# Causal masking of the row-maximum pass moved from an accumulating TensorE matmul to a fused add-and-max on VectorE

A Trainium2 kernel in raw Bass, reviewed for correctness before it was run.

## The reference

~~~python
import numpy as np
import jax
import jax.numpy as jnp
def _softmax(x, axis=-1):
    return jax.nn.softmax(x, axis=axis)
def _gelu(x):
    return jax.nn.gelu(x, approximate=True)
def _silu(x):
    return jax.nn.silu(x)
def _sigmoid(x):
    return jax.nn.sigmoid(x)
def _layernorm(x, axis=-1, eps=1e-05):
    m = jnp.mean(x, axis=axis, keepdims=True)
    v = jnp.var(x, axis=axis, keepdims=True)
    return (x - m) / jnp.sqrt(v + eps)
def _scatter_add(tgt, idx, src, axis=0):
    return tgt.at[idx].add(src)
def _segment_sum(src, seg, n):
    return jax.ops.segment_sum(src, seg, n)
kernel_name = 'mk_seq_preln_d1_jaxref_r4_0fe826'
def setup_inputs(seed: int=0):
    np.random.seed(seed)
    _w = jnp.asarray
    def _L0_attn_setup():
        import jax, jax.numpy as jnp
        import numpy as np
        N_HEADS = 16
        key = jax.random.key(seed)
        ks = jax.random.split(key, 6)
        B, C, E = (2, 512, 256)
        s = 1.0 / np.sqrt(E)
        return {'x': jax.random.normal(ks[0], (B, C, E), jnp.float32), 'Wq': jax.random.normal(ks[1], (E, E), jnp.float32) * s, 'Wk': jax.random.normal(ks[2], (E, E), jnp.float32) * s, 'Wv': jax.random.normal(ks[3], (E, E), jnp.float32) * s, 'Wo': jax.random.normal(ks[4], (E, E), jnp.float32) * s, 'bo': jnp.zeros((E,), jnp.float32)}
    _L0_attn_in = _L0_attn_setup()
    def _L0_ffn_setup():
        import jax, jax.numpy as jnp
        import numpy as np
        BLOCK_SIZE = 32
        FP6_E2M3_MAX = 7.5
        def _build_fp6_e2m3_grid():
            vals = set()
            for bits in range(64):
                s = bits >> 5 & 1
                e = bits >> 3 & 3
                m = bits & 7
                v = m / 8.0 if e == 0 else (1.0 + m / 8.0) * 2.0 ** (e - 1)
                vals.add(-v if s else v)
            return np.array(sorted(vals), dtype=np.float32)
        _GRID = jnp.asarray(_build_fp6_e2m3_grid())
        def _nearest_on_grid(x, grid):
            idx = jnp.clip(jnp.searchsorted(grid, x), 0, grid.shape[0] - 1)
            idx_lo = jnp.maximum(idx - 1, 0)
            v_hi = grid[idx]
            v_lo = grid[idx_lo]
            return jnp.where(jnp.abs(x - v_lo) <= jnp.abs(x - v_hi), v_lo, v_hi)
        def _mx_quantize(t, eps=1e-30):
            rows, K = t.shape
            blocks = t.reshape(rows, K // BLOCK_SIZE, BLOCK_SIZE)
            scales = jnp.maximum(jnp.max(jnp.abs(blocks), axis=-1) / FP6_E2M3_MAX, eps)
            q = _nearest_on_grid(blocks / scales[..., None], _GRID)
            return (q, scales)
        key = jax.random.key(seed)
        k1, k2, k3 = jax.random.split(key, 3)
        x = jax.random.normal(k1, (8, 2048, 256), dtype=jnp.float32)
        weight = jax.random.normal(k2, (256, 256), dtype=jnp.float32) * 0.02
        bias = jax.random.normal(k3, (256,), dtype=jnp.float32) * 0.02
        return {'x': x, 'weight': weight, 'bias': bias}
    _L0_ffn_in = _L0_ffn_setup()
    _d = {'L0_attn_x': _L0_attn_in['x'], 'L0_attn_Wq': _L0_attn_in['Wq'], 'L0_attn_Wk': _L0_attn_in['Wk'], 'L0_attn_Wv': _L0_attn_in['Wv'], 'L0_attn_Wo': _L0_attn_in['Wo'], 'L0_attn_bo': _L0_attn_in['bo'], 'L0_ffn_weight': _L0_ffn_in['weight'], 'L0_ffn_bias': _L0_ffn_in['bias']}
    _x0 = _d['L0_attn_x']
    _d['L0_attn_x'] = jax.random.normal(jax.random.fold_in(jax.random.key(seed), 1), (4, 2048, 256), dtype=_x0.dtype)
    del _x0
    return _d
def reference(L0_attn_x, L0_attn_Wq, L0_attn_Wk, L0_attn_Wv, L0_attn_Wo, L0_attn_bo, L0_ffn_weight, L0_ffn_bias):
    def _L0_attn_ref(x, Wq, Wk, Wv, Wo, bo):
        import jax, jax.numpy as jnp
        import numpy as np
        N_HEADS = 16
        B, C, E = x.shape
        H = N_HEADS
        D = E // H
        q = (x @ Wq).reshape(B, C, H, D).transpose(0, 2, 1, 3)
        k = (x @ Wk).reshape(B, C, H, D).transpose(0, 2, 1, 3)
        v = (x @ Wv).reshape(B, C, H, D).transpose(0, 2, 1, 3)
        scores = jnp.einsum('bhqd,bhkd->bhqk', q, k)
        causal = jnp.tril(jnp.ones((C, C), dtype=bool))
        scores = jnp.where(causal, scores, -jnp.inf)
        attn = jax.nn.softmax(scores / jnp.sqrt(jnp.float32(E)), axis=-1)
        ctx = jnp.einsum('bhqk,bhkd->bhqd', attn, v)
        ctx = ctx.transpose(0, 2, 1, 3).reshape(B, C, E)
        return ctx @ Wo + bo
    def _L0_ffn_ref(x, weight, bias):
        import jax, jax.numpy as jnp
        import numpy as np
        BLOCK_SIZE = 32
        FP6_E2M3_MAX = 7.5
        def _build_fp6_e2m3_grid():
            vals = set()
            for bits in range(64):
                s = bits >> 5 & 1
                e = bits >> 3 & 3
                m = bits & 7
                v = m / 8.0 if e == 0 else (1.0 + m / 8.0) * 2.0 ** (e - 1)
                vals.add(-v if s else v)
            return np.array(sorted(vals), dtype=np.float32)
        _GRID = jnp.asarray(_build_fp6_e2m3_grid())
        def _nearest_on_grid(x, grid):
            idx = jnp.clip(jnp.searchsorted(grid, x), 0, grid.shape[0] - 1)
            idx_lo = jnp.maximum(idx - 1, 0)
            v_hi = grid[idx]
            v_lo = grid[idx_lo]
            return jnp.where(jnp.abs(x - v_lo) <= jnp.abs(x - v_hi), v_lo, v_hi)
        def _mx_quantize(t, eps=1e-30):
            rows, K = t.shape
            blocks = t.reshape(rows, K // BLOCK_SIZE, BLOCK_SIZE)
            scales = jnp.maximum(jnp.max(jnp.abs(blocks), axis=-1) / FP6_E2M3_MAX, eps)
            q = _nearest_on_grid(blocks / scales[..., None], _GRID)
            return (q, scales)
        batch_shape = x.shape[:-1]
        in_features = x.shape[-1]
        x2 = x.astype(jnp.float32).reshape(-1, in_features)
        w2 = weight.astype(jnp.float32)
        xq, xs = _mx_quantize(x2)
        wq, ws = _mx_quantize(w2)
        xd = (xq * xs[..., None]).reshape(x2.shape)
        wd = (wq * ws[..., None]).reshape(w2.shape)
        out = xd @ wd.T + bias
        return out.reshape(*batch_shape, -1)
    x = L0_attn_x
    x = x + _L0_attn_ref(_layernorm(x, axis=-1), L0_attn_Wq, L0_attn_Wk, L0_attn_Wv, L0_attn_Wo, L0_attn_bo)
    x = x + _L0_ffn_ref(_layernorm(x, axis=-1), L0_ffn_weight, L0_ffn_bias)
    return x
_drawn_inputs = setup_inputs
def setup_inputs(seed=0):
    import zlib
    import numpy as np
    out = dict(_drawn_inputs(seed))
    spreads = {'L0_attn_bo': (0.0, 0.1)}
    factors = {'L0_ffn_bias': 2.938}
    for name, (base, spread) in spreads.items():
        noise = np.random.default_rng([zlib.crc32(name.encode()), seed]).standard_normal(out[name].shape)
        drawn = base * np.exp(spread * noise) if base else spread * noise
        out[name] = jnp.asarray(drawn.astype(out[name].dtype))
    for name, factor in factors.items():
        out[name] = (out[name] * factor).astype(out[name].dtype)
    return out
~~~

## The kernel before

This version passed the check below.

Parts that the change does not touch are left out, as marked.

~~~python
import concourse.bass as bass
from concourse import mybir
from contextlib import ExitStack
F32 = mybir.dt.float32
BF16 = mybir.dt.bfloat16
I32 = mybir.dt.int32
ALU = mybir.AluOpType
ACT = mybir.ActivationFunctionType
AX = mybir.AxisListType
P = 128
B, C, E = 4, 2048, 256
H, D = 16, 16
HG = 4
NG = B * H // HG
CHUNK = 512
NCH = B * C // CHUNK
TILES = CHUNK // P
QC = C // CHUNK
KB = C // P
EH = E // P
LEVELS = 3
ROWS = 6 * D
VW = D + 1
SCALE = 1.0 / float(E) ** 0.5
EPS = 1e-5
MASKED = -1e38
BLOCK = 32
FP6_MAX = 7.5
MIN_SCALE = 1e-30
ROUND = 1.5 * 2.0 ** 20
EXPONENT = 0x7F800000
def key_blocks(qc):
    diagonal, full = [TILES * qc + j for j in range(TILES)], list(range(TILES * qc))
    mixed = []
    for kb in diagonal:
        mixed += [kb] + full[:1]
        full = full[1:]
    return mixed + full
NK = NG * QC
QCS = [k % QC for k in range(NK)]
SIZES = [TILES * (qc + 1) for qc in QCS]
FIRSTS = [sum(SIZES[:k]) for k in range(NK)]
STEPS = [(k, kb) for k in range(NK) for kb in key_blocks(QCS[k])]
NS = len(STEPS)
DIAGONAL = [s for s, (k, kb) in enumerate(STEPS) if kb >= TILES * QCS[k]]
DIAGONAL_NO = {s: n for n, s in enumerate(DIAGONAL)}
GROUP_STEPS = NS // NG
NPROBS = 4
UNITS, UNIT_STEPS = [], []
for k in range(NK):
    for t in range(TILES * QCS[k], TILES * (QCS[k] + 1)):
        for c in range(QCS[k] + 1):
            j = t % TILES
            heads = 1 if c < QCS[k] or j > 1 else 4 // (j + 1)
            UNIT_STEPS.append([len(UNITS) + i for i in range(HG // heads)])
            UNITS += [(k, t, c, i * heads, heads) for i in range(HG // heads)]
UNITS_DONE = [sum(1 for u in UNITS if u[0] <= k) for k in range(NK)]
def unit_width(n):
    k, t, c, first, heads = UNITS[n]
    return CHUNK if c < QCS[k] else (t % TILES + 1) * P
PRO = 19
MAX_LEAD = 21
SLOTS = range(-PRO, NS + 200)
def max_steps_until(p):
    if p < 0:
        return max(0, min(4, 2 * (p + PRO - 10))) + max(0, min(8, 2 * (p + PRO - 13)))
    if p < 7:
        return 12 + (p + 1) * 12 // 7
# ... lines 69 to 71 left out
UNITS_AT = {p: [n for m in range(max_steps_until(p - 1) if p > -PRO else 0, max_steps_until(p))
                for n in UNIT_STEPS[m]] for p in SLOTS}
MAX_DONE = [min(p for p in SLOTS if max_steps_until(p) >= FIRSTS[k] + SIZES[k]) for k in range(NK)]
AT, FILLED = {}, {}
# ... lines 76 to 195 left out
PROJECTED = {}
for n in range(QC):
    PROJECTED[n] = place_project(n, -PRO + 3 * n)
OUT_AT, DONE_AT = {}, {}
for b in range(B):
# ... lines 201 to 205 left out
    for c in range(QC):
# ... lines 207 to 210 left out
        if late(n) and c == 1:
            free = OUT_AT[n - 1] + 4
        OUT_AT[n] = max(ready, free)
        DONE_AT[n] = place_output(n, OUT_AT[n])
for g in range(NG):
    for c in range(QC):
        p = max(GROUP_STEPS * (g - 1) + 2 + 3 * c, -PRO)
        n = QC * (g // QC) + c
        p = max(p, PROJECTED[n] + 1)
        sync(p, "load_rows", g, c)
        sync(max(p, GROUP_STEPS * (g - 1) + 5 + 3 * c), "load_values", g, c)
vector(-PRO + 4, 3.0, "weights", 0)
vector(-PRO + 6, 3.0, "weights", 1)
item(-PRO + 10, 0.5, "turn_weights")
SLOTS = range(-PRO, max(p for kind, p in AT) + 3)
SCORE_BANKS, ACC_BANK, RING_BANKS = [0, 1, 2], 3, [4, 5, 6, 7]
RING = len(RING_BANKS)
ITEM_KINDS = ("turn_max", "turn_acc", "turn_x", "project", "project_v", "turn_weights", "turn_ctx", "attend", "turn_xd",
              "feed")
BY_SCALAR = ("turn_x", "project", "project_v", "turn_max", "turn_ctx", "turn_xd")
def share(things, slot, slots):
    return things[slot * len(things) // slots:(slot + 1) * len(things) // slots]
USES = []
UNIT_USE, ITEM_USE, ITEM_NO = {}, {}, {}
n_scalar = n_vector = 0
for p in SLOTS:
    for n in UNITS_AT.get(p, []):
        UNIT_USE[n] = len(USES)
        USES.append(("unit", n + 1))
    for kind in ITEM_KINDS:
        for which in at(kind, p):
            what = (kind, *which)
            ITEM_USE[what] = len(USES)
            if kind in BY_SCALAR:
                n_scalar += 1
                ITEM_NO[what] = n_scalar
                USES.append(("scalar", n_scalar))
            else:
                n_vector += 1
                ITEM_NO[what] = n_vector
                USES.append(("vector", n_vector))
def out_set(n):
    return n % 2 if late(n) else 0
def before_in_set(n):
    same = [m for m in range(n) if out_set(m) == out_set(n)]
    return (same[-1] if same else None), len(same)
def layer_kernel(nc, x, wq, wk, wv, wo, bo, wf, bf, out):
    qk_scratch = nc.dram_tensor("qk_scratch", [2, LEVELS, E, B * C], BF16, kind="Internal").ap()
    v_scratch = nc.dram_tensor("v_scratch", [B, QC, H // HG, P, TILES * HG * VW], F32, kind="Internal").ap()
    ctx_scratch = nc.dram_tensor("ctx_scratch", [B, QC, H // HG, P, TILES * HG * D], F32, kind="Internal").ap()
    x_dram = x.rearrange("b (n j p) e -> (b n) p j e", p=P, j=TILES)
    out_dram = out.rearrange("b (n j p) e -> (b n) p j e", p=P, j=TILES)
    with ExitStack() as stack:
        def sbuf(name, shape, dt=F32):
            return stack.enter_context(nc.sbuf_tensor(name, [P] + shape, dt))
        def sem(name):
            return stack.enter_context(nc.semaphore(name))
        ident = sbuf("ident", [P])
        identb = sbuf("identb", [P], BF16)
        maskb = sbuf("maskb", [P], BF16)
        zerob = sbuf("zerob", [CHUNK], BF16)
        onesb = sbuf("onesb", [P], BF16)
        half_power = sbuf("half_power", [TILES])
        w_q = sbuf("w_q", [EH, E])
        w_k = sbuf("w_k", [EH, E])
        w_v = sbuf("w_v", [EH, E])
        w_o = sbuf("w_o", [EH, E])
        w_f = sbuf("w_f", [EH, E])
        w_fT = sbuf("w_fT", [EH, E])
        bias_in = [sbuf(f"bias_in{i}", [E]) for i in range(2)]
        bias_part = sbuf("bias_part", [LEVELS, E], BF16)
        bias_sum = sbuf("bias_sum", [E])
        bias_rows = [sbuf(f"bias_rows{i}", [E], BF16) for i in range(2)]
        k_rows = [sbuf(f"k_rows{u}", [HG, C], BF16) for u in range(2)]
        q_rows = [sbuf(f"q_rows{u}", [QC, HG, CHUNK], BF16) for u in range(2)]
        v_in = [sbuf(f"v_in{u}", [KB, HG * VW]) for u in range(2)]
        probs = [sbuf(f"probs{u}", [HG, CHUNK]) for u in range(NPROBS)]
        acc_sb = sbuf("acc_sb", [CHUNK])
        max_parts = [sbuf(f"max_parts{u}", [HG, TILES, QC]) for u in range(2)]
        neg_rest = [sbuf(f"neg_rest{u}", [HG * TILES]) for u in range(2)]
        neg_max = [sbuf(f"neg_max{u}", [LEVELS, HG * TILES], BF16) for u in range(2)]
        max_rows = [sbuf(f"max_rows{u}", [P], BF16) for u in range(2)]
        inv_den = sbuf("inv_den", [TILES, HG])
        ctx_out = [sbuf(f"ctx_out{u}", [TILES, HG, D]) for u in range(2)]
        stats = sbuf("stats", [TILES, 6])
        moments = sbuf("moments", [TILES, 2])
        inv_dev = sbuf("inv_dev", [TILES])
        shop = [sbuf("shop", [2 * TILES * E + 2 * EH * CHUNK + 2 * CHUNK + LEVELS * CHUNK
                              + 2 * H // HG * TILES * HG * VW]),
                sbuf("out_shop", [8 * TILES * E])]
# ... lines 301 to 305 left out
        x_in = [view(0, TILES * E).rearrange("p (j e) -> p j e", j=TILES) for u in range(2)]
        xnT = [view(0, EH * CHUNK).rearrange("p (e n) -> p e n", e=EH) for u in range(2)]
        proj = [view(0, CHUNK) for u in range(2)]
        parts = [view(0, LEVELS * CHUNK // 2).bitcast(BF16).rearrange("p (l n) -> p l n", l=LEVELS) for u in range(2)]
        v_out = [view(0, H // HG * TILES * HG * VW).rearrange("p (g j h d) -> p g j h d", g=H // HG, j=TILES, h=HG)
                 for u in range(2)]
        ctx_in, outT, x_mid, grid_in, shift_hi, shift_lo, odd_sum, grid = ([None] * 2 for i in range(8))
        for w in range(2):
            taken[0] = 0
            s = 1 - w
            ctx_in[w] = view(s, TILES * E).rearrange("p (j e) -> p j e", j=TILES)
            outT[w] = view(s, EH * CHUNK).rearrange("p (e n) -> p e n", e=EH)
            x_mid[w] = view(s, TILES * E).rearrange("p (j e) -> p j e", j=TILES)
            grid_in[w], shift_hi[w], shift_lo[w], odd_sum[w], grid[w] = (view(s, TILES * E) for i in range(5))
        NB = TILES * E // BLOCK
        HALF = TILES * E // 2
# ... lines 322 to 327 left out
        psum = stack.enter_context(nc.psum_tensor("psum", [P, 8, CHUNK], F32))
        bank = [psum[:, i, :] for i in range(8)]
        acc_bank = bank[ACC_BANK]
        def ring_bank(use):
            return bank[RING_BANKS[use % RING]]
        consts_ready = sem("consts_ready")
        const_step = sem("const_step")
        rows_of_ones = sem("rows_of_ones")
# ... lines 336 to 356 left out
        unit_ready = sem("unit_ready")
        unit_used = sem("unit_used")
        max_ready = sem("max_ready")
        neg_ready = sem("neg_ready")
# ... lines 361 to 381 left out
        NW = 5
        N_WEIGHTS = NW * 16 + 2 * LEVELS * 16
# ... lines 384 to 386 left out
        def emptied(eng, use):
            if use >= RING:
                by, count = USES[use - RING]
                if by == "unit":
                    eng.wait_ge(unit_used, count)
                elif by == "scalar":
                    eng.wait_ge(scalar_emptied, count)
                else:
                    eng.wait_ge(vector_emptied, count)
        K_STACK = ((0, 3, 0, 1), (3, 2, 0, 1), (5, 1, 0, 1))
        Q_STACK = ((0, 3, 0, 0), (3, 2, 1, 0), (5, 1, 2, 0))
        @block.sync
        def _(sp):
# ... lines 400 to 420 left out
            def load_rows(g, c):
# ... lines 422 to 424 left out
                if g >= 2:
                    sp.wait_ge(scores_ready, (g - 1) * GROUP_STEPS * HG)
                tokens, head_row = n * CHUNK, (g % QC) * HG * D
                for which, rows, stack_ in ((0, q_rows, Q_STACK), (1, k_rows, K_STACK)):
                    for first, count, part, step in stack_:
                        for r in range(count):
                            src = qk_scratch[which, part + step * r, head_row:head_row + HG * D, tokens:tokens + CHUNK]
                            dst = rows[u][(first + r) * D:(first + r + 1) * D]
                            dst = dst[:, :, c * CHUNK:(c + 1) * CHUNK] if which else dst[:, c, :, :]
                            sp.dma_start(dst, src.rearrange("(h r) n -> r h n", h=HG)).then_inc(kq_loaded[u][c], 16)
            def load_values(g, c):
                u, n = g % 2, QC * (g // QC) + c
# ... lines 437 to 441 left out
            def load_max(k):
                g, qc = divmod(k, QC)
                sp.wait_ge(scalar_emptied, ITEM_NO["turn_max", k])
                for l in range(LEVELS):
                    dst = q_rows[g % 2][ROWS + l:ROWS + l + 1, qc, :, :]
                    sp.dma_start(dst.rearrange("o h (t n) -> o (h t) n", n=P),
                                 max_rows[k % 2][l * HG * TILES:(l + 1) * HG * TILES, :]
                                 ).then_inc(row_loaded[k % 2], 16)
            def store_ctx(k):
                g, qc = divmod(k, QC)
                sp.wait_ge(vector_emptied, ITEM_NO["turn_acc", k])
                sp.dma_start(ctx_scratch[g // QC, qc, g % QC],
                             ctx_out[k % 2][:, :, :, :].rearrange("p j h d -> p (j h d)")
                             ).then_inc(ctx_stored[k % 2], 16)
# ... lines 456 to 476 left out
                sp.dma_start(out_dram[n], x_mid[w]).then_inc(y_stored[w], 16)
            for p in SLOTS:
                for k, in at("load_max", p):
                    load_max(k)
                for k, in at("store_ctx", p):
                    store_ctx(k)
                for r, in at("store_qk", p):
                    store_qk(r)
                for n, in at("store_v", p):
                    store_v(n)
                for n, in at("load_x", p):
                    load_x(n)
                    if n == 0:
                        load_weights()
                for g, c in at("load_rows", p):
                    load_rows(g, c)
                for g, c in at("load_values", p):
                    load_values(g, c)
                for n, in at("store_out", p):
                    store_out(n)
                for n, in at("load_out", p):
                    load_out(n)
            for w in range(2):
                sp.wait_ge(y_stored[w], 16 * sum(1 for n in range(NCH) if out_set(n) == w))
        @block.gpsimd
        def _(pool):
            nc.gpsimd.memset(ident[:, :], 0.0)
            nc.gpsimd.memset(maskb[:, :], 0.0)
            nc.gpsimd.memset(half_power[:, :], -0.5)
            nc.gpsimd.memset(identb[:, :], 0.0).then_inc(const_step, 1)
            pool.wait_ge(const_step, 1)
            for m in (ident, identb):
                nc.gpsimd.affine_select(out=m[:, :], in_=m[:, :], compare_op=ALU.not_equal, fill=1.0, base=0,
                                        pattern=[[-1, P]], channel_multiplier=1)
            nc.gpsimd.affine_select(out=maskb[:, :], in_=maskb[:, :], compare_op=ALU.is_ge, fill=MASKED, base=0,
                                    pattern=[[-1, P]], channel_multiplier=1).then_inc(consts_ready, 1)
            pool.wait_ge(consts_ready, 1)
            links = [0]
            def link(instruction):
                links[0] += 1
                instruction.then_inc(pool_chain, 1)
                pool.wait_ge(pool_chain, links[0])
            def mask(s):
                k, kb = STEPS[s]
                j = kb - TILES * QCS[k]
                pool.wait_ge(probs_ready, (s + 1) * HG)
                tri = probs[s % NPROBS][:, :, j * P:(j + 1) * P]
                nc.gpsimd.affine_select(out=tri, in_=tri, compare_op=ALU.is_ge, fill=0.0, base=0,
                                        pattern=[[0, HG], [1, P]], channel_multiplier=-1).then_inc(probs_masked, 1)
            def inverse_deviation(inv, mom):
                link(nc.gpsimd.tensor_scalar(inv, mom, EPS, 1.0, ALU.add, ALU.mult))
                return nc.gpsimd.tensor_tensor(out=inv, in0=inv, in1=half_power[:, :], op=ALU.pow)
            def deviation(n):
                pool.wait_ge(moments_ready, n + 1)
                wait(pool, xn_ready, 2 * n)
                inverse_deviation(inv_dev[:, :], moments[:, :, 1]).then_inc(deviation_ready, 1)
            def normal(n, a):
                pool.wait_ge(deviation_ready, n + 1)
                for j in (2 * a, 2 * a + 1):
                    ins = nc.gpsimd.tensor_scalar(x_in[n % 2][:, j, :], x_in[n % 2][:, j, :], moments[:, j, 0:1],
                                                  inv_dev[:, j:j + 1], ALU.subtract, ALU.mult)
                ins.then_inc(xn_ready, 1)
            def split(r):
                v = r % 2
                pool.wait_ge(scalar_emptied, ITEM_NO["project", r // 4, r % 4])
                wait(pool, qk_stored[v], 16 * (r // 2))
                link(nc.gpsimd.tensor_copy(parts[v][:, 0, :], proj[v]))
                nc.gpsimd.tensor_tensor(out=proj[v], in0=proj[v], in1=parts[v][:, 0, :], op=ALU.subtract
                                        ).then_inc(rest_ready, 1)
            def split_low(r):
                v = r % 2
                pool.wait_ge(rest_ready, r + 1)
                link(nc.gpsimd.tensor_copy(parts[v][:, 1, :], proj[v]))
                nc.gpsimd.tensor_tensor(out=parts[v][:, 2, :], in0=proj[v], in1=parts[v][:, 1, :], op=ALU.subtract
                                        ).then_inc(low_ready, 1)
            def split_max(k):
                u = k % 2
                pool.wait_ge(max_ready, k + 1)
                if k >= 2:
                    pool.wait_ge(for_scalar, ITEM_NO["turn_max", k - 2])
                link(nc.gpsimd.tensor_copy(neg_max[u][:, 0, :], neg_rest[u][:, :]))
                link(nc.gpsimd.tensor_tensor(out=neg_rest[u][:, :], in0=neg_rest[u][:, :], in1=neg_max[u][:, 0, :],
                                             op=ALU.subtract))
                link(nc.gpsimd.tensor_copy(neg_max[u][:, 1, :], neg_rest[u][:, :]))
                nc.gpsimd.tensor_tensor(out=neg_max[u][:, 2, :], in0=neg_rest[u][:, :], in1=neg_max[u][:, 1, :],
                                        op=ALU.subtract).then_inc(neg_ready, 1)
            def deviation2(n):
# ... lines 564 to 569 left out
            def normal2(n, a):
# ... lines 571 to 575 left out
                for j in (2 * a, 2 * a + 1):
                    ins = nc.gpsimd.tensor_scalar(grid_in[w][:, j * E:(j + 1) * E], x_mid[w][:, j, :],
                                                  moments2[w][:, j, 0:1], inv_dev2[w][:, j:j + 1],
                                                  ALU.subtract, ALU.mult)
# ... lines 580 to 584 left out
            def divide(n, a):
                w = out_set(n)
                pool.wait_ge(scale_ready, n + 1)
                nc.gpsimd.tensor_tensor(out=blocks(grid_in[w], a), in0=blocks(grid_in[w], a),
                                        in1=per_block(inv_scale[w], a), op=ALU.mult).then_inc(divided, 1)
            def half(t, a):
                return t[:, a * HALF:(a + 1) * HALF]
            def odd(n, a):
# ... lines 593 to 595 left out
                if before is not None:
                    pool.wait_ge(grid_ready, 2 * before + 2)
                link(nc.gpsimd.tensor_tensor(out=half(odd_sum[w], a), in0=half(grid_in[w], a), in1=half(shift_hi[w], a),
                                             op=ALU.add))
            def odd_back(n, a):
# ... lines 601 to 620 left out
            for u in range(2):
                nc.gpsimd.memset(k_rows[u][ROWS:ROWS + LEVELS, :, :], 1.0).then_inc(rows_of_ones, 1)
                pool.wait_ge(rows_of_ones, u + 1)
            for p in SLOTS:
# ... lines 625 to 653 left out
        def _(act):
            act.wait_ge(zeros_ready, 1)
            def probabilities(s, h):
# ... lines 657 to 662 left out
                nc.scalar.activation(probs[s % NPROBS][:, h, a:CHUNK], bank[SCORE_BANKS[n % 3]][:, a:CHUNK], ACT.Exp,
                                     scale=SCALE).then_inc(probs_ready, 1)
            def copy_acc(k):
                act.wait_ge(values_done, FIRSTS[k] + SIZES[k])
# ... lines 667 to 675 left out
            def take_turned_x(n, e):
                act.wait_ge(for_scalar, ITEM_NO["turn_x", n, e])
                nc.scalar.copy(xnT[n % 2][:, e, :], ring_bank(ITEM_USE["turn_x", n, e])).then_inc(scalar_emptied, 1)
            def take_projected(n, m):
                r = 4 * n + m
                act.wait_ge(for_scalar, ITEM_NO["project", n, m])
                wait(act, low_ready, r - 1)
                nc.scalar.copy(proj[r % 2], ring_bank(ITEM_USE["project", n, m])).then_inc(scalar_emptied, 1)
            def take_projected_v(n, j):
                act.wait_ge(for_scalar, ITEM_NO["project_v", n, j])
# ... lines 686 to 690 left out
            def take_turned_ctx(n, e):
# ... lines 692 to 694 left out
                if before is not None:
                    act.wait_ge(for_vector, ITEM_NO["feed", before, 1])
                nc.scalar.copy(outT[w][:, e, :], ring_bank(ITEM_USE["turn_ctx", n, e])).then_inc(scalar_emptied, 1)
            def take_turned_xd(n, e):
                act.wait_ge(for_scalar, ITEM_NO["turn_xd", n, e])
                act.wait_ge(for_vector, ITEM_NO["attend", n, 1])
                nc.scalar.copy(outT[out_set(n)][:, e, :], ring_bank(ITEM_USE["turn_xd", n, e])
                               ).then_inc(scalar_emptied, 1)
            def take_items(p):
# ... lines 704 to 727 left out
        def _(dve):
# ... lines 729 to 739 left out
            WB = EH * E // BLOCK
            wf_flat = w_f[:, :, :].rearrange("p e n -> p (e n)")
            w_lo, w_hi, w_even, w_odd = (probs[0][:, h, :] for h in range(HG))
            def split_bias():
                dve.wait_ge(weights_loaded, N_WEIGHTS)
                dve.wait_ge(consts_ready, 1)
                dve.wait_ge(zeros_ready, 1)
                L = slice(0, LEVELS)
                for i in range(2):
# ... lines 749 to 754 left out
                    for l in range(1, LEVELS):
                        link(nc.vector.tensor_scalar(b, bias_part[L, l, :], ident[L, l:l + 1], None, ALU.mult))
                        link(nc.vector.tensor_tensor(out=bias_sum[L, :], in0=bias_sum[L, :], in1=b, op=ALU.add))
                    nc.vector.tensor_copy(bias_rows[i][L, :], bias_sum[L, :]).then_inc(bias_ready, 1)
                    dve.wait_ge(bias_ready, i + 1)
            def scale_weights():
                t3 = wf_flat.rearrange("p (a b) -> p a b", b=BLOCK)
                amax, scale, inv = block_max[0][:, 0:WB], block_scale[0][:, 0:WB], inv_scale[0][:, 0:WB]
                link(nc.vector.tensor_reduce(amax, t3, AX.X, ALU.max, apply_absolute_value=True))
                link(nc.vector.tensor_scalar(scale, amax, 1.0 / FP6_MAX, MIN_SCALE, ALU.mult, ALU.max))
                link(nc.vector.reciprocal(inv, scale))
                link(nc.vector.tensor_tensor(out=t3, in0=t3, in1=inv[:, :, None].broadcast_to([P, WB, BLOCK]),
                                             op=ALU.mult))
                link(nc.vector.tensor_scalar(w_lo.bitcast(I32), wf_flat.bitcast(I32), EXPONENT, None,
                                             ALU.bitwise_and))
                link(nc.vector.tensor_scalar(w_hi, w_lo, 1.0, ROUND + 0.125, ALU.max, ALU.mult))
                link(nc.vector.tensor_scalar(w_lo, w_lo, 1.0, ROUND, ALU.max, ALU.mult))
            def round_weights():
                for total, shift in ((w_even, w_lo), (w_odd, w_hi)):
                    link(nc.vector.tensor_tensor(out=total, in0=wf_flat, in1=shift, op=ALU.add))
                    link(nc.vector.tensor_tensor(out=total, in0=total, in1=shift, op=ALU.subtract))
                link(nc.vector.tensor_tensor(out=w_even, in0=w_even, in1=w_odd, op=ALU.min))
                nc.vector.tensor_tensor(out=wf_flat.rearrange("p (a b) -> p a b", b=BLOCK),
                                        in0=w_even.rearrange("p (a b) -> p a b", b=BLOCK),
                                        in1=block_scale[0][:, 0:WB][:, :, None].broadcast_to([P, WB, BLOCK]),
                                        op=ALU.mult).then_inc(wf_ready, 1)
            def take_unit(n):
                k, t, c, first, heads = UNITS[n]
                width = unit_width(n)
                dve.wait_ge(unit_ready, n + 1)
                nc.vector.tensor_reduce(max_parts[k % 2][:, first:first + heads, t % TILES, c],
                                        ring_bank(UNIT_USE[n])[:, 0:heads * width]
                                        .rearrange("p (h n) -> p h n", h=heads), AX.X, ALU.max).then_inc(unit_used, 1)
            def maximum(k):
                dve.wait_ge(unit_used, UNITS_DONE[k])
                wait(dve, neg_ready, k - 1)
                nc.vector.tensor_reduce(neg_rest[k % 2][:, :].rearrange("p (h t) -> p h t", h=HG),
                                        max_parts[k % 2][:, :, :, 0:QCS[k] + 1], AX.X, ALU.max, negate=True
                                        ).then_inc(max_ready, 1)
            def normalise(k):
                turned = ring_bank(ITEM_USE["turn_acc", k]).rearrange("p (j h d) -> p j h d", j=TILES, h=HG)
                dve.wait_ge(for_vector, ITEM_NO["turn_acc", k])
                nc.vector.reciprocal(inv_den[:, :, :], turned[:, :, :, D]).then_inc(den_inverted, 1)
                dve.wait_ge(den_inverted, k + 1)
                wait(dve, ctx_stored[k % 2], 16 * (k // 2))
                nc.vector.tensor_tensor(out=ctx_out[k % 2][:, :, :, :], in0=turned[:, :, :, 0:D],
                                        in1=inv_den[:, :, :, None].broadcast_to([P, TILES, HG, D]),
                                        op=ALU.mult).then_inc(vector_emptied, 1)
            def take_turned_weights():
                dve.wait_ge(for_vector, ITEM_NO["turn_weights",])
                nc.vector.tensor_copy(w_fT[:, :, :], ring_bank(ITEM_USE["turn_weights",])
                                      .rearrange("p (e n) -> p e n", e=EH)).then_inc(vector_emptied, 1)
            def add_to_x(n, a, what):
                w = out_set(n)
                mine = x_mid[w][:, 2 * a:2 * a + 2, :]
                dve.wait_ge(for_vector, ITEM_NO[what, n, a])
                nc.vector.tensor_tensor(out=mine, in0=ring_bank(ITEM_USE[what, n, a])
                                        .rearrange("p (j e) -> p j e", e=E), in1=mine, op=ALU.add
                                        ).then_inc(vector_emptied, 1)
            def take_items(p):
# ... lines 815 to 912 left out
            def quick_even(n, a):
# ... lines 914 to 918 left out
                link(nc.vector.tensor_tensor(out=half(grid[w], a), in0=half(grid_in[w], a), in1=half(shift_lo[w], a),
                                             op=ALU.add))
            def quick_even_back(n, a):
                w = out_set(n)
# ... lines 923 to 939 left out
            def output_work(p):
# ... lines 941 to 946 left out
                for n, a in at("block_max", p):
                    largest_of_blocks(n, a)
                for n, in at("scale", p):
                    scales(n)
                for n, a in at("quick_divide", p):
# ... lines 952 to 964 left out
            for p in SLOTS:
# ... lines 966 to 974 left out
                        output_work(p)
                for k, in at("maximum", p):
                    maximum(k)
                for step, in at("weights", p):
                    if step == 0:
                        split_bias()
                        scale_weights()
                    else:
                        round_weights()
        @block.tensor
        def _(pe):
            pe.wait_ge(consts_ready, 1)
            pe.wait_ge(weights_loaded, N_WEIGHTS)
            pe.wait_ge(zeros_ready, 1)
            nc.tensor.matmul(acc_bank, zerob[:, 0:P], zerob[:, :], start=True, stop=True)
            def unit(n):
                k, t, c, first, heads = UNITS[n]
                g, qc = divmod(k, QC)
                u, width = g % 2, unit_width(n)
                if n == UNITS_DONE[k - 1] * (k > 0):
                    pe.wait_ge(kq_loaded[u][qc], 192 * (g // 2 + 1))
                emptied(pe, UNIT_USE[n])
                dst = ring_bank(UNIT_USE[n])
                for i in range(heads):
                    ins = nc.tensor.matmul(dst[:, i * width:(i + 1) * width],
                                           q_rows[u][0:ROWS, qc, first + i, t % TILES * P:(t % TILES + 1) * P],
                                           k_rows[u][0:ROWS, first + i, c * CHUNK:c * CHUNK + width],
                                           start=True, stop=c < qc)
                    if c == qc:
                        ins = nc.tensor.matmul(dst[:, (i + 1) * width - P:(i + 1) * width], identb[:, :], maskb[:, :],
                                               start=False, stop=True)
                ins.then_inc(unit_ready, 1)
            def scores(s, h):
                k, kb = STEPS[s]
                g, qc = divmod(k, QC)
                u, a, n = g % 2, max(kb - TILES * qc, 0) * P, s * HG + h
                if s == FIRSTS[k] and h == 0:
                    pe.wait_ge(row_loaded[k % 2], 48 * (k // 2 + 1))
                    if k == 0:
                        pe.wait_ge(rows_of_ones, 2)
                wait(pe, probs_ready, n - 2)
                nc.tensor.matmul(bank[SCORE_BANKS[n % 3]][:, a:CHUNK],
                                 k_rows[u][0:ROWS + LEVELS, h, kb * P:(kb + 1) * P],
                                 q_rows[u][0:ROWS + LEVELS, qc, h, a:CHUNK],
                                 start=True, stop=True).then_inc(scores_ready, 1)
            def values(s):
                k, kb = STEPS[s]
                g, qc = divmod(k, QC)
                u, a = g % 2, max(kb - TILES * qc, 0) * P
                if s in DIAGONAL_NO:
                    pe.wait_ge(probs_masked, DIAGONAL_NO[s] + 1)
                else:
                    pe.wait_ge(probs_ready, (s + 1) * HG)
                if s == FIRSTS[k]:
                    pe.wait_ge(v_loaded[u][qc], 16 * (g // 2 + 1))
                    wait(pe, acc_copied, k)
                for h in range(HG):
                    ins = nc.tensor.matmul(psum[32 * h:32 * h + VW, ACC_BANK, a:CHUNK],
                                           v_in[u][:, kb, h * VW:(h + 1) * VW], probs[s % NPROBS][:, h, a:CHUNK],
                                           start=s == FIRSTS[k], stop=s == FIRSTS[k] + SIZES[k] - 1)
                ins.then_inc(values_done, 1)
            def turn_max(k):
                pe.wait_ge(neg_ready, k + 1)
                use = ITEM_USE["turn_max", k]
                emptied(pe, use)
                nc.tensor.transpose(ring_bank(use)[0:LEVELS * HG * TILES, :].bitcast(BF16)[:, 0:P],
                                    neg_max[k % 2][:, :, :].rearrange("p l n -> p (l n)"), identb[:, :]
                                    ).then_inc(for_scalar, 1)
            def turn_acc(k):
# ... lines 1044 to 1046 left out
                for j in range(TILES):
                    ins = nc.tensor.transpose(ring_bank(use)[:, j * P:(j + 1) * P], acc_sb[:, j * P:(j + 1) * P],
                                              ident[:, :])
                ins.then_inc(for_vector, 1)
            def turn_tiles(use, t, e):
                emptied(pe, use)
                for j in range(TILES):
                    ins = nc.tensor.transpose(ring_bank(use)[:, j * P:(j + 1) * P], t[:, j, e * P:(e + 1) * P],
                                              ident[:, :])
                ins.then_inc(for_scalar, 1)
            def project(n, m):
# ... lines 1058 to 1061 left out
                for e in range(EH):
                    ins = nc.tensor.matmul(ring_bank(use), w[:, e, (m % 2) * P:(m % 2 + 1) * P], xnT[n % 2][:, e, :],
                                           start=e == 0, stop=e == EH - 1)
                ins.then_inc(for_scalar, 1)
            def linear(use, tiles, xT, w, start):
                for j, t in enumerate(tiles):
                    for e in range(EH):
                        ins = nc.tensor.matmul(ring_bank(use)[:, j * E:(j + 1) * E], xT[:, e, t * P:(t + 1) * P],
                                               w[:, e, :], start=start and e == 0,
                                               stop=e == EH - 1 and (start or j == 1))
                return ins
            def project_v(n, j):
                pe.wait_ge(scalar_emptied, ITEM_NO["turn_x", n, EH - 1])
                use = ITEM_USE["project_v", n, j]
                emptied(pe, use)
                linear(use, (2 * j, 2 * j + 1), xnT[n % 2], w_v, True).then_inc(for_scalar, 1)
            def turn_weights():
                pe.wait_ge(wf_ready, 1)
                use = ITEM_USE["turn_weights",]
                emptied(pe, use)
                for o in range(EH):
                    for e in range(EH):
                        ins = nc.tensor.transpose(ring_bank(use)[:, e * E + o * P:e * E + (o + 1) * P],
                                                  w_f[:, o, e * P:(e + 1) * P], ident[:, :])
                ins.then_inc(for_vector, 1)
            def bias(use, i):
                nc.tensor.matmul(ring_bank(use), onesb[:, :], bias_rows[i][:, None, :].broadcast_to([P, 2, E]),
                                 start=True, stop=False)
            def attend(n, a):
                pe.wait_ge(scalar_emptied, ITEM_NO["turn_ctx", n, EH - 1])
# ... lines 1092 to 1094 left out
                bias(use, 0)
                linear(use, (2 * a, 2 * a + 1), outT[out_set(n)], w_o, False).then_inc(for_vector, 1)
            def feed(n, a):
                pe.wait_ge(scalar_emptied, ITEM_NO["turn_xd", n, EH - 1])
# ... lines 1099 to 1101 left out
                bias(use, 1)
                linear(use, (2 * a, 2 * a + 1), outT[out_set(n)], w_fT, False).then_inc(for_vector, 1)
            def items(p):
                for k, in at("turn_max", p):
# ... lines 1106 to 1138 left out
_INS = ["L0_attn_x", "L0_attn_Wq", "L0_attn_Wk", "L0_attn_Wv", "L0_attn_Wo", "L0_attn_bo", "L0_ffn_weight",
        "L0_ffn_bias"]
def kernel(**inputs):
# ... lines 1142 to 1147 left out
    for name in _INS:
        a = np.ascontiguousarray(inputs[name])
        arrays[f"in_{name}"] = a
        args.append(nc.dram_tensor(f"in_{name}", a.shape, mb.dt.from_np(a.dtype), kind="ExternalInput").ap())
    out = nc.dram_tensor("out", (B, C, E), F32, kind="ExternalOutput").ap()
# ... lines 1153 to 1156 left out
~~~

## The change

The row-maximum pass needs causal masking only in the chunk that holds the diagonal. The old code added the mask with a second bf16 matmul of `identb` and `maskb` per head. The new code drops that matmul and keeps an fp32 `causal` tile on chip, with zeros everywhere and a triangle of `MASKED` in the last 128 columns. For diagonal units VectorE runs `tensor_tensor_reduce`, which adds the matching tail of `causal` to the scores in PSUM and takes the row maximum straight into `max_parts`, taking work off TensorE.

~~~diff
--- before.py
+++ after.py
@@ -23,8 +23,9 @@
 VW = D + 1
 SCALE = 1.0 / float(E) ** 0.5
 EPS = 1e-5
 MASKED = -1e38
+LOWEST = -3e38
 BLOCK = 32
 FP6_MAX = 7.5
 MIN_SCALE = 1e-30
 ROUND = 1.5 * 2.0 ** 20
@@ -266,9 +267,10 @@
         def sem(name):
             return stack.enter_context(nc.semaphore(name))
         ident = sbuf("ident", [P])
         identb = sbuf("identb", [P], BF16)
-        maskb = sbuf("maskb", [P], BF16)
+        causal = sbuf("causal", [CHUNK])
+        masked = sbuf("masked", [CHUNK])
         zerob = sbuf("zerob", [CHUNK], BF16)
         onesb = sbuf("onesb", [P], BF16)
         half_power = sbuf("half_power", [TILES])
         w_q = sbuf("w_q", [EH, E])
@@ -500,16 +502,17 @@
                 sp.wait_ge(y_stored[w], 16 * sum(1 for n in range(NCH) if out_set(n) == w))
         @block.gpsimd
         def _(pool):
             nc.gpsimd.memset(ident[:, :], 0.0)
-            nc.gpsimd.memset(maskb[:, :], 0.0)
+            nc.gpsimd.memset(causal[:, :], 0.0)
             nc.gpsimd.memset(half_power[:, :], -0.5)
             nc.gpsimd.memset(identb[:, :], 0.0).then_inc(const_step, 1)
             pool.wait_ge(const_step, 1)
             for m in (ident, identb):
                 nc.gpsimd.affine_select(out=m[:, :], in_=m[:, :], compare_op=ALU.not_equal, fill=1.0, base=0,
                                         pattern=[[-1, P]], channel_multiplier=1)
-            nc.gpsimd.affine_select(out=maskb[:, :], in_=maskb[:, :], compare_op=ALU.is_ge, fill=MASKED, base=0,
+            triangle = causal[:, CHUNK - P:CHUNK]
+            nc.gpsimd.affine_select(out=triangle, in_=triangle, compare_op=ALU.is_ge, fill=MASKED, base=0,
                                     pattern=[[-1, P]], channel_multiplier=1).then_inc(consts_ready, 1)
             pool.wait_ge(consts_ready, 1)
             links = [0]
             def link(instruction):
@@ -781,8 +784,18 @@
             def take_unit(n):
                 k, t, c, first, heads = UNITS[n]
                 width = unit_width(n)
                 dve.wait_ge(unit_ready, n + 1)
+                if c == QCS[k]:
+                    if n == 0:
+                        dve.wait_ge(consts_ready, 1)
+                    for i in range(heads):
+                        ins = nc.vector.tensor_tensor_reduce(
+                            out=masked[:, 0:width], in0=ring_bank(UNIT_USE[n])[:, i * width:(i + 1) * width],
+                            in1=causal[:, CHUNK - width:CHUNK], scale=1.0, scalar=LOWEST, op0=ALU.add, op1=ALU.max,
+                            accum_out=max_parts[k % 2][:, first + i, t % TILES, c:c + 1])
+                    ins.then_inc(unit_used, 1)
+                    return
                 nc.vector.tensor_reduce(max_parts[k % 2][:, first:first + heads, t % TILES, c],
                                         ring_bank(UNIT_USE[n])[:, 0:heads * width]
                                         .rearrange("p (h n) -> p h n", h=heads), AX.X, ALU.max).then_inc(unit_used, 1)
             def maximum(k):
@@ -998,12 +1011,9 @@
                 for i in range(heads):
                     ins = nc.tensor.matmul(dst[:, i * width:(i + 1) * width],
                                            q_rows[u][0:ROWS, qc, first + i, t % TILES * P:(t % TILES + 1) * P],
                                            k_rows[u][0:ROWS, first + i, c * CHUNK:c * CHUNK + width],
-                                           start=True, stop=c < qc)
-                    if c == qc:
-                        ins = nc.tensor.matmul(dst[:, (i + 1) * width - P:(i + 1) * width], identb[:, :], maskb[:, :],
-                                               start=False, stop=True)
+                                           start=True, stop=True)
                 ins.then_inc(unit_ready, 1)
             def scores(s, h):
                 k, kb = STEPS[s]
                 g, qc = divmod(k, QC)
~~~

## The check

The check is the build for the chip, then a run in the instruction-level simulator with its race detector on. The run must end, and the outputs must be finite and agree with the reference within bounds. The ways it can end:

A. it passes
B. a data race: two accesses to the same memory (SBUF, PSUM or DRAM) that nothing orders, a PSUM bank conflict among them
C. a semaphore race: a wait that different increments can meet, or an increment or clear that is not ordered with a wait and can change what the wait sees
D. deadlock or hang: instructions wait on each other for ever, whether the build finds the cycle, the simulator stops, or the run times out
E. NaN or inf turns up in an output or on the way
F. wrong values: finite, but they differ from the reference by more than the check allows
G. a read of memory that was never written or still holds another tile's data, or an access out of bounds
H. the build refuses the kernel: no space, an operand or instruction that the hardware rules do not allow, or a check of the builder such as low-precision accumulation
I. the chip stops the program with an error

## The review, before the run

**Scratch tile `masked`.** This new buffer is written more than once. In `take_unit` each head runs `tensor_tensor_reduce(out=masked[:, 0:width], ...)`, and every call starts at column 0.

Unit 0 is k=0, t=0, c=0, so `heads` = 4 and `width` = 128. Four consecutive VectorE instructions therefore write the same 128 columns of `masked`. Only the last carries `ins.then_inc(unit_used, 1)`, and there is no wait between heads.

Tile t=1 gives two units of two heads at 256 columns. Tiles t=2 and t=3 give four units each, at 384 and 512 columns. Between units the only wait is `dve.wait_ge(unit_ready, n + 1)`. That comes from TensorE, which may run up to four ring uses ahead, so it does not prove that the previous VectorE write has finished.

Nothing reads `masked`, so values cannot suffer. As accesses, though, these are write-after-write pairs ordered by program order alone. The Trainium skill's page "VectorE: DVE Perf Modes" says that the drain between operations is not a data-visibility fence, though what it measured is read-after-write.

The rest of the kernel never relies on program order for such reuse on VectorE or GpSimd. Dependent steps go through `link(...)`. `deviation` even waits on its own engine with `wait(pool, xn_ready, 2 * n)` before overwriting `inv_dev`. Unwaited rewrites occur on TensorE, as PSUM accumulation. If the detector treats VectorE completion as separate from issue, unit 0 is reported at its second head. If it accepts in-order writes of one engine, this is harmless. No line closes the question.

**`max_parts`.** Each head writes its own `[P, 1]` at `first + i, t % TILES, c:c + 1`. `maximum` waits `unit_used >= UNITS_DONE[k]`, and the last head's increment covers the earlier heads by in-order completion. GpSimd's `normal` uses the same pattern. Every entry in `0:QCS[k] + 1` is written. Safe.

**`causal`.** The memset precedes the identb memset that increments `const_step`. The pool waits on that, and the triangle's `affine_select` increments `consts_ready`. Unit 0 has `c == QCS[k]`, so the `if n == 0` wait does run and covers all later units. GpSimd waits on nothing from VectorE before that point. Safe.

**Ring banks.** `emptied` waits for `unit_used` to reach n+1. There is still one increment per unit, on its last read, so TensorE cannot overwrite a bank that is still being read. `unit_ready` still rises once per unit. No count changes and no cycle of waits is added.

**Matmul flags.** Each diagonal head is now one matmul with `start=True, stop=True` on its own columns. No group is left open for a later start to disturb.

**Mask geometry.** Output partitions are queries and columns are keys. The select keeps p − column ≥ 0. `causal[:, CHUNK - width:CHUNK]` places the triangle on the last 128 of 128, 256, 384 or 512 columns, exactly where `maskb` was added.

**Numerics.** Unmasked scores gain 0.0. Masked ones become about −1e38, above the `LOWEST` = −3e38 seed and finite in fp32. The maximum is unchanged, provided `scalar` seeds the reduction as its use here implies.

**Operands.** There is one PSUM input and one SBUF input, all fp32, with equal `[P, width]` shapes. This meets the limit on the skill's "PSUM — Partial Sum Buffer" page. Whether the builder accepts add with max here is not visible.

**Space.** Adding 4096 bytes and dropping 256 brings the tensors to roughly 206,000 bytes per partition, counting an estimate for the hidden statistics tiles. The skill's "SBUF — State Buffer" page gives about 208 KiB usable, or 212,992 bytes. It fits.

**Removed name.** The diff removes all visible uses of `maskb`. `identb` is still needed by `turn_max`.

The least trusted place is the reuse of `masked[:, 0:width]` across heads with no wait.

A 0.37, B 0.47, C 0.01, D 0.02, E 0.01, F 0.04, G 0.01, H 0.06, I 0.01

Forecast: B

## The result

The version failed with a data race.

~~~text
RaceCondition: Single-core race (core 0)
WRITE(masked) without proper synchronization with prior op WRITE(masked) which is DVE instruction #107, but this WRITE is only synchronized with DVE instructions through #104.
Prior Instruction I-11119 : DVE TENSOR_TENSOR_REDUCE_ADD_MAX wait:S[consts_ready]>=1 out=[dt.float32@masked_set:[[512, 128], [1, 128]], dt.float32@max_parts0_set:[[64, 128], [1, 1]]] in=[dt.float32@psum_set+3584:[[4096, 128], [1, 128]], dt.float32@causal_set+384:[[512, 128], [1, 128]], -300000000000000000000000000000000000000, 1] isa_opcode=174 verify=True op_name=TENSOR_TENSOR_REDUCE_ADD_MAX rd1_en=True subdim=0 shape=CustomDveShape.TTSS imm2=0.0 row=1 perf_max=0 stateful=False 
Current Instruction I-11120 : DVE TENSOR_TENSOR_REDUCE_ADD_MAX out=[dt.float32@masked_set:[[512, 128], [1, 128]], dt.float32@max_parts0_set+16:[[64, 128], [1, 1]]] in=[dt.float32@psum_set+3712:[[4096, 128], [1, 128]], dt.float32@causal_set+384:[[512, 128], [1, 128]], -300000000000000000000000000000000000000, 1] isa_opcode=174 verify=True op_name=TENSOR_TENSOR_REDUCE_ADD_MAX rd1_en=True subdim=0 shape=CustomDveShape.TTSS imm2=0.0 row=1 perf_max=0 stateful=False 
~~~

## The repair

A later version passed the same check. Against the failing version:

~~~diff
--- before.py
+++ after.py
@@ -263,19 +263,18 @@
     out_dram = out.rearrange("b (n j p) e -> (b n) p j e", p=P, j=TILES)
     with ExitStack() as stack:
         def sbuf(name, shape, dt=F32):
             return stack.enter_context(nc.sbuf_tensor(name, [P] + shape, dt))
         def sem(name):
             return stack.enter_context(nc.semaphore(name))
         ident = sbuf("ident", [P])
         identb = sbuf("identb", [P], BF16)
         causal = sbuf("causal", [CHUNK])
-        masked = sbuf("masked", [CHUNK])
         zerob = sbuf("zerob", [CHUNK], BF16)
         onesb = sbuf("onesb", [P], BF16)
         half_power = sbuf("half_power", [TILES])
         w_q = sbuf("w_q", [EH, E])
         w_k = sbuf("w_k", [EH, E])
         w_v = sbuf("w_v", [EH, E])
         w_o = sbuf("w_o", [EH, E])
         w_f = sbuf("w_f", [EH, E])
         w_fT = sbuf("w_fT", [EH, E])
@@ -783,21 +782,21 @@
                                         op=ALU.mult).then_inc(wf_ready, 1)
             def take_unit(n):
                 k, t, c, first, heads = UNITS[n]
                 width = unit_width(n)
                 dve.wait_ge(unit_ready, n + 1)
                 if c == QCS[k]:
                     if n == 0:
                         dve.wait_ge(consts_ready, 1)
                     for i in range(heads):
+                        mine = ring_bank(UNIT_USE[n])[:, i * width:(i + 1) * width]
                         ins = nc.vector.tensor_tensor_reduce(
-                            out=masked[:, 0:width], in0=ring_bank(UNIT_USE[n])[:, i * width:(i + 1) * width],
-                            in1=causal[:, CHUNK - width:CHUNK], scale=1.0, scalar=LOWEST, op0=ALU.add, op1=ALU.max,
+                            out=mine, in0=mine, in1=causal[:, CHUNK - width:CHUNK], scale=1.0, scalar=LOWEST, op0=ALU.add, op1=ALU.max,
                             accum_out=max_parts[k % 2][:, first + i, t % TILES, c:c + 1])
                     ins.then_inc(unit_used, 1)
                     return
                 nc.vector.tensor_reduce(max_parts[k % 2][:, first:first + heads, t % TILES, c],
                                         ring_bank(UNIT_USE[n])[:, 0:heads * width]
                                         .rearrange("p (h n) -> p h n", h=heads), AX.X, ALU.max).then_inc(unit_used, 1)
             def maximum(k):
                 dve.wait_ge(unit_used, UNITS_DONE[k])
                 wait(dve, neg_ready, k - 1)
~~~

## Which parts matter

Each of these was run through the same check:

- only the part of the repair at lines 792 to 794 (from `ins = nc.vector.tensor_tensor_reduce(`) of the failing version: passed the check

## Why

**The fault.** `tensor_tensor_reduce` has two results: the elementwise sum in `out` and the row maximum in `accum_out`. Only the maximum is wanted. The failing version sends the sum to one scratch tile, `out=masked[:, 0:width]`, inside `for i in range(heads):`. Every head starts at column 0 of that tile, and no wait stands between heads.

**The trip.** The tool's two operands can be counted out.

- Unit 0 has k=0, t=0, c=0, so `heads` is 4 and `width` is 128.
- The prior instruction reads `psum_set+3584`, which is column 0 of bank 7 (7 × 512). It writes `max_parts0_set` at offset 0 and carries `wait:S[consts_ready]>=1`. In `take_unit` that wait is emitted only for `n == 0`, so this is head 0 of unit 0.
- The current instruction reads `psum_set+3712`, 128 columns further on. It writes `max_parts0_set+16`, where 16 is one head step of `[HG, TILES, QC]` (4 × 4). This is head 1 of the same unit.
- Both write `masked_set` at offset 0 over 128 columns.

**Why nothing orders the pair.** Head 0 increments nothing, because `ins.then_inc(unit_used, 1)` is attached only to the last head. Head 1 waits on nothing. The last VectorE completion that VectorE has observed is #104, and the prior write is #107. Being issued in order on VectorE is not enough for the detector.

The same holds from one unit to the next. `dve.wait_ge(unit_ready, n + 1)` follows TensorE, and TensorE's `emptied` looks back four ring uses. It therefore need not prove that the previous unit's VectorE write has finished. The run stopped at the first pair, so those later pairs were never reported.

**The repair.** The lines that matter are `mine = ring_bank(UNIT_USE[n])[:, i * width:(i + 1) * width]` and `out=mine, in0=mine`. The run with only that part passed. Each head now writes its sum back over its own scores in PSUM:

- Heads of one unit have disjoint columns: 4 × 128, 2 × 256, 1 × 384 or 1 × 512, all within one bank.
- Neighbouring uses fall in different ring banks.
- A later use of the same bank comes after `unit_used`, through `emptied` on TensorE. If that use is another unit, VectorE's wait on `unit_ready` follows.

No wait was added. The target that had two unordered writers is gone, so the cause is removed and the message is not merely hidden. Overwriting the scores loses nothing, because the unit's maximum is the only thing taken from that bank before `unit_used` rises.

Deleting `masked = sbuf("masked", [CHUNK])` has nothing to do with the cure. The partial run kept the tile allocated, unused, and passed. The deletion only returns 2048 bytes per partition.

**Not settled.** VectorE instructions #105 and #106 are not shown. Giving each head but the last its own increment on a separate semaphore, so that the counts of `unit_used` stay as they are, and waiting on it, and on `unit_used` for the last head, would order the writes too, at the cost of a wait per head (not run).

## On a chip

By the code, this fault would do no harm on a chip: `masked` is only ever written, never read, so the order in which the writes land cannot reach an output. The Trainium skill's page "VectorE: DVE Perf Modes" measures stale same-engine reads after writes and reports no measurement of two writes; of what is shown, only the checker objects; no chip run is shown.

## The review in hindsight

The review forecast B and was right. The deciding step was to take unit 0 with real numbers: `heads` = 4, `width` = 128, "Four consecutive VectorE instructions therefore write the same 128 columns of `masked`", with the increment only on the last. It then refused to accept `unit_ready` as an ordering, since that semaphore comes from TensorE. Its conditional prediction, "unit 0 is reported at its second head" if the detector treats completion as separate from issue, is exactly the pair in the message.

It also separated the two questions correctly: no value could suffer, yet the accesses were unordered. Keeping 0.37 on A reflected one open point, whether the detector accepts in-order writes of one engine, and no line in the code states that rule. The best evidence in the code was the contrast the review drew, with dependent VectorE and GpSimd steps going through `link(...)`. No real flaw in the steps it closed as safe was exposed by the runs.

## What to carry to other kernels

When a fused instruction replaces a plain reduction, look at its second output: a throwaway scratch tile is still a write, and the detector reports two unordered writes to it even if nobody reads it. Issue order on VectorE did not count as an ordering here, and a wait on another engine's semaphore helps only if that semaphore's chain leads back to the completion of the earlier write, or of a later instruction on the same engine that covers it. Sending the unwanted output to storage that each trip already owns, with its reuse already guarded, removed the race without a new wait.
